# A change to a kernel

A Trainium2 kernel in raw Bass. Each change is traced through the code before it is run; then its result is given, and at the end why.

## The inputs

The reference program's inputs, by name, type and shape:

~~~text
x: float32 [4, 128, 512]
ctx_768: float32 [4, 2048, 384]
mask_BxS_bf1: bool [4, 128]
mask_BxS2_bf1: bool [4, 2048]
L0_xattn_Wq: float32 [512, 128]
L0_xattn_Wk: float32 [384, 128]
L0_xattn_Wv: float32 [384, 512]
L0_xattn_W_film_in: float32 [512, 1024]
L0_xattn_b_film_in: float32 [1024]
L0_xattn_W_film_out: float32 [512, 1024]
L0_xattn_b_film_out: float32 [1024]
L0_xattn_g_norm_in: float32 [512]
L0_xattn_b_norm_in: float32 [512]
L0_xattn_g_norm_out: float32 [512]
L0_xattn_b_norm_out: float32 [512]
L0_xattn_g_ffn: float32 [512]
L0_xattn_b_ffn: float32 [512]
L0_xattn_W1: float32 [512, 2048]
L0_xattn_b1: float32 [2048]
L0_xattn_W2: float32 [2048, 512]
L0_xattn_b2: float32 [512]
L0_xattn_log_dt: float32 [512]
L0_xattn_A_re: float32 [512, 64]
L0_xattn_A_im: float32 [512, 64]
L0_xattn_C_re: float32 [512, 64]
L0_xattn_C_im: float32 [512, 64]
L0_xattn_D_skip: float32 [512]
L0_xattn_mod_gate: float32 []
L0_attn_Wq: float32 [512, 512]
L0_attn_Wk: float32 [512, 512]
L0_attn_Wv: float32 [512, 512]
L0_attn_Wo: float32 [512, 512]
L0_ffn_gate_w: float32 [16, 512]
L0_ffn_w1: float32 [16, 512, 1024]
L0_ffn_w2: float32 [16, 1024, 512]
~~~

## The kernel

This version passes the check below. Parts that the changes do not touch are left out, as marked.

~~~python
import math
from contextlib import ExitStack
import numpy as np
import concourse.bass as bass
from concourse import mybir
P = 128
B, T, D = 4, 128, 512
G, DV = 2048, 384
XH, DH = 4, 32
TOPK = 32
NCH = 32
NST = 64
HID = 4 * D
NH = 16
E, F, CAP = 16, 1024, 80
KD = D // P
KV = DV // P
GC, GT = G // 512, G // P
NT = B * XH
LA, LB = 8, 16
SCALE = 1.0 / math.sqrt(DH)
EPS = 1e-5
MASKED = -1.0e30
TAKEN = -3.0e38
ROUND = float(1.5 * 2 ** 23)
TWO_PI = 6.283185
NSLOT = E * CAP
# ... lines 28 to 35 stand in the diff
VECS = ("b2", "g_out", "b_out")
QKV_BANK = (6, 7, 6, 7, 0, 1, 2, 3, 6, 7, 0, 1)
# ... lines 38 to 44 stand in the diff
    _at += _w
NCONST = _at
NEAR = CONST["fxa"][0]
def shape_constants():
    c = np.zeros((P, NCONST), np.float32)
    def put(name, a):
        at, w = CONST[name]
        c[:, at:at + w] = a
    s = np.arange(P)[:, None].astype(np.float64)
    f = np.arange(P)[None, :].astype(np.float64)
    ang = 2 * np.pi * s * f / (2 * P)
    nyq = (-1.0) ** np.arange(P)
    put("ident", np.eye(P))
    put("fxa", np.cos(ang))
    fxb = -np.sin(ang)
    put("fkb", fxb)
    fxb = fxb.copy(); fxb[:, 0] = nyq
    put("fxb", fxb)
    fkp = np.cos(ang); fkp[:, 0] = nyq
    put("fkp", fkp)
    w = np.where(np.arange(P) == 0, 1.0, 2.0)[:, None] / (2 * P)
    put("ga", w * np.cos(ang.T))
    gb = -w * np.sin(ang.T)
    gb[0, :] = nyq / (2 * P)
    put("gb", gb)
    q = np.arange(P)
    put("causal", np.where(q[None, :] > q[:, None], MASKED, 0.0))
# ... lines 72 to 78 stand in the diff
    put("sign", 2 * top - 1)
    put("mhalf", -0.5)
    put("one", 1.0)
    put("sel", (q[:, None] % B == np.arange(B)[None, :]).astype(float))
    put("spare", NSLOT + P * np.arange(2 * B)[None, :] + q[:, None])
    return c
def sums_until(i):
    return 3 * (i // XH) + max(i % XH, 1)
def build(nc, I, out, xrows, yrows, kdram):
    fp32, bf16, u32, u8 = mybir.dt.float32, mybir.dt.bfloat16, mybir.dt.uint32, mybir.dt.uint8
    ALU, ACT, AX = mybir.AluOpType, mybir.ActivationFunctionType, mybir.AxisListType
    ctx = ExitStack()
    with ctx:
# ... lines 92 to 97 left out
        S_ = Sems()
        X = sb("X", [P, B, D])
        XT = sb("XT", [P, B, D])
        TT = sb("TT", [P, KD, D])
# ... lines 102 to 137 left out
        PR = sb("PR", [P, B, E])
# ... lines 139 to 141 left out
        OH = sb("OH", [P, B, 2, E])
        PICK = sb("PICK", [P, B, E], bf16)
        TRIB = sb("TRIB", [P, P], bf16)
        RK = sb("RK", [P, B, E])
        RT = sb("RT", [P, B, E])
# ... lines 147 to 152 left out
        GWT = sb("GWT", [P, KD, E])
        SCU = sb("SCU", [P, B, 2], u32)
        SC2 = sb("SC2", [P, B, 2])
# ... lines 156 to 162 left out
        AR = sb("AR", [P, AR_W])
        def at(off, *shape):
            n = int(np.prod(shape))
            assert off + n <= AR_W
            v = AR[:, off:off + n]
            if len(shape) == 2:
                v = v.rearrange("p (a b) -> p a b", b=shape[1])
            elif len(shape) == 3:
                v = v.rearrange("p (a b c) -> p a b c", b=shape[1], c=shape[2])
            return v
# ... lines 173 to 176 left out
        W = [at(23552, G), X[:, :, :].rearrange("p b d -> p (b d)")]
        DS = TT[:, :, :].rearrange("p k d -> p (k d)")
# ... lines 179 to 181 left out
        SA = [at(31744 + 512 * n, D) for n in range(4)] + [CCT[:, n, :] for n in range(3)] \
            + [TT[:, n, :] for n in range(3)] + [at(31744 + 512 * n, D) for n in range(2)]
# ... lines 184 to 201 left out
        CTT, XL = at(15360, KD, B * T), at(17408, B, D)
# ... lines 203 to 212 left out
        ZRO = at(5632, D)
        XG = at(15872, NXC, D)
        XET = at(8192, KD, NSLOT + TAIL)
        EW = [at(0, 2, KD * F), at(29696, 2, KD * F), at(21504, 2, KD * F)]
        EW1 = [w.rearrange("p a (k n) -> p a k n", k=KD) for w in EW]
        EW2 = [w.rearrange("p a (k n) -> p a k n", k=F // P) for w in EW]
        GA = at(15872, B, 2, D)
        H, HTL = CCT[:, 0:2, :].rearrange("p a b -> p (a b)"), CCT[:, 2, :]
        HT = TT[:, 0:2, :].rearrange("p a (b c) -> p (a b) c", c=P)
        HTT = TT[:, 2, :].rearrange("p (a b) -> p a b", b=P)
# ... lines 223 to 228 stand in the diff
            o, w = CONST[name]
            return CST[0:rows, o:o + w]
        ident = c("ident")
        PS = ctx.enter_context(nc.psum_tensor("PS", [P, 8, 512], fp32))
        block = ctx.enter_context(nc.Block())
        class Chain:
            def __init__(self, eng, name):
                self.eng, self.sem, self.n = eng, S_[name], 0
            def __call__(self, ins):
                self.n += 1
# ... lines 239 to 241 left out
        def _(eng):
            def load(dst, src, sem):
                eng.dma_start(dst, src).then_inc(S_[sem], 16)
            ctxv = I["ctx"].rearrange("b (j p) d -> b p j d", p=P)
            cxtv = I["ctxT"].rearrange("b (j p) g -> b p j g", p=P)
            def load_ctxT(n):
                b, k = divmod(n, GC)
                load(CXT[n if n < 4 else n % 2], cxtv[b, :, :, k * 512:k * 512 + 512],
                     f"ld_cxt{n if n < 4 else n % 2}")
            def load_ctx(b):
                for k in range(GC):
                    load(CTX[:, 4 * k:4 * k + 4, :], ctxv[b, :, 4 * k:4 * k + 4, :], f"ld_ctx{k}")
            load(X[:, :, :], I["x"].rearrange("b t d -> t b d"), "ld_x")
            load(CST[:, 0:NEAR], I["consts"][:, 0:NEAR], "ld_c")
            load(WK[:, :, :], I["Wk"].rearrange("(k p) n -> p k n", p=P), "ld_wk")
            load_ctxT(0)
            load(WQ[:, :, :], I["Wq"].rearrange("(k p) n -> p k n", p=P), "ld_w")
            load_ctxT(1)
            load(MU8[:, :].rearrange("p g -> p g"),
# ... lines 261 to 266 left out
            for n, a in ((2, "C_re"), (3, "C_im")):
                for half in (0, NST):
                    load(ABC[half:half + NST, n, :], I[a], "ld_cf")
            load(CST[:, NEAR:NCONST], I["consts"][:, NEAR:NCONST], "ld_far")
            load(TM8[:, :], I["mask_x"], "ld_small")
            load(MG[:, :], I["mod_gate"].partition_broadcast(P), "ld_small")
            load(DSK[:, :], I["D_skip"], "ld_small")
            load(B1[:, :], I["b1"], "ld_small")
            load(GWT[:, :, :], I["gate_w"].rearrange("(k p) e -> p k e", p=P), "ld_small")
            load(GFF[:, :], I["g_ffn"], "ld_small")
            load(BFF[:, :], I["b_ffn"], "ld_small")
            eng.wait_ge(S_["zero"], 1)
            eng.dma_start(xrows[0:NSLOT, :].rearrange("(c p) d -> p c d", p=P),
                          ZRO.unsqueeze(1).broadcast_to([P, NXC, D])).then_inc(S_["st_zero"], 16)
# ... lines 281 to 295 left out
            for k in range(KD):
                load(WFI[k], I["W_film_in"][k * P:(k + 1) * P, :], "ld_wfi")
            load(G_IN, I["g_in"].partition_broadcast(P), "ld_vin")
            load(B_IN, I["b_in"].partition_broadcast(P), "ld_vin")
            eng.wait_ge(S_["s_ps"], GC * NPH)
            load(WV[:, :, :], I["Wv"].rearrange("(k p) n -> p k n", p=P), "ld_wv")
# ... lines 302 to 304 left out
            for v, a in ((BFI, "b_film_in"), (BFO, "b_film_out")):
                load(v.rearrange("p a b -> p (a b)"), I[a].partition_broadcast(P), "ld_bf")
            eng.wait_ge(S_["masked"], NT - 2)
            for k in range(2):
                load(WFO[k], I["W_film_out"][k * P:(k + 1) * P, :], "ld_wfo")
            eng.wait_ge(S_["masked"], NT)
            for k in range(2, KD):
                load(WFO[k], I["W_film_out"][k * P:(k + 1) * P, :], "ld_wfo")
            kv = kdram.rearrange("(g d) (a m) -> (d a) g m", d=16, m=LB)
            eng.wait_ge(S_["diag"], 4)
            eng.dma_start(kv, RD).then_inc(S_["st_k"], 16)
            eng.wait_ge(S_["st_k"], 16)
            load(KRAW, kdram.rearrange("(k p) l -> p k l", p=P), "ld_k")
            eng.wait_ge(S_["added"], 3 * B)
            load(X[:, :, :], I["x"].rearrange("b t d -> t b d"), "ld_x")
            eng.wait_ge(S_["cc_ps"], B)
            load(W1[:, :, :], I["W1"].rearrange("(k p) n -> p k n", p=P), "ld_w1")
            eng.wait_ge(S_["ct_ps"], KD + 1)
            for n in VECS:
                load(VEC[n], I[n].partition_broadcast(P), "ld_vec")
            eng.wait_ge(S_["x3"], B)
            load(W2[:, :, :], I["W2"].rearrange("(k p) n -> p k n", p=P), "ld_w2")
            eng.wait_ge(S_["f1_ps"], HID // P)
            for n, a in enumerate(("Aq", "Ak", "Av", "Ao")):
                load(WTR[:, n, :, :], I[a].rearrange("(k p) n -> p k n", p=P), f"ld_attn{n}")
            w1v = I["w1"].rearrange("e (k p) n -> e p k n", p=P)
            w2v = I["w2"].rearrange("e (k p) n -> e p k n", p=P)
            def load_half(s):
                for x in range(2):
                    if s in UP:
                        load(EW1[s % 3][:, x, :, :], w1v[2 * UP.index(s) + x], f"ld_e{s % 3}")
                    else:
                        load(EW2[s % 3][:, x, :, :], w2v[2 * DOWN.index(s) + x], f"ld_e{s % 3}")
            eng.wait_ge(S_["f2_ps"], B)
            load_half(0)
            eng.wait_ge(S_["av_ps"], 4)
            load_half(1)
            eng.wait_ge(S_["o_ps"], B)
            load_half(2)
# ... lines 344 to 350 stand in the diff
                else:
                    eng.wait_ge(S_["m2_ps"], DOWN.index(s - 3) + 1)
                load_half(s)
            for b in range(B):
                eng.wait_ge(S_["fin"], b + 1)
                eng.dma_start(out[b], X[:, b, :]).then_inc(S_["st_out"], 16)
            eng.wait_ge(S_["st_out"], 16 * B)
        @block.gpsimd
        def _(eng):
            link = Chain(eng, "pool_chain")
            def rstd(n, lo=0, hi=B):
                eng.wait_ge(S_["var"], n)
                eng.tensor_tensor(RS[:, lo:hi], VE[:, lo:hi], c("mhalf")[:, lo:hi], ALU.pow).then_inc(S_["rstd"], 1)
# ... lines 364 to 387 left out
            def magnitudes(q):
# ... lines 389 to 391 left out
                for lo, hi in ((0, NST), (NST, 0)):
                    eng.dma_start(PW[hi:hi + NST], PM[lo:lo + NST]).then_inc(S_["swap"], 16)
# ... lines 394 to 403 left out
            def gains(b):
                eng.wait_ge(S_["xn"], b + 1)
                link(eng.tensor_tensor(XL[:, b, :], XL[:, b, :], G_IN, ALU.mult))
                eng.tensor_tensor(XL[:, b, :], XL[:, b, :], B_IN, ALU.add).then_inc(S_["xlg"], 1)
            def ratios():
                are, aim, cr, ci = (ABC[:, n, :] for n in range(4))
                tt, ts = eng.tensor_tensor, eng.tensor_scalar
# ... lines 411 to 421 left out
            def coefficients():
                tt, ts = eng.tensor_tensor, eng.tensor_scalar
                mul, add, sub = ALU.mult, ALU.add, ALU.subtract
                eng.wait_ge(S_["s4"], 4)
                link(ts(SA[6], SA[5], 1.0, None, add))
                link(tt(SA[4], SA[6], SA[4], mul))
                link(tt(SA[2], SA[2], SA[2], mul))
                link(ts(SA[2], SA[2], -2.0, None, mul))
# ... lines 430 to 436 left out
                link(ts(A1, SA[2], c("sign"), 1.0, mul, mul))
# ... lines 438 to 444 left out
            eng.tensor_scalar(SELB[:, :], c("sel"), 1.0, None, ALU.mult).then_inc(S_["selb"], 1)
# ... lines 446 to 448 left out
            eng.tensor_tensor(RS2[:, :], VE2[:, :], c("mhalf"), ALU.pow).then_inc(S_["rstd"], 1)
# ... lines 450 to 468 left out
            eng.wait_ge(S_["gate"], 4)
# ... lines 470 to 472 left out
            eng.tensor_scalar(IDB[:, :], ident, 1.0, None, ALU.mult).then_inc(S_["maskb"], 1)
# ... lines 474 to 476 left out
                rstd(4 + b, b, b + 1)
            for b in range(B):
                rstd(8 + 2 * b, b, b + 1)
                rstd(9 + 2 * b, b, b + 1)
            for b in range(B):
                rstd(16 + b, b, b + 1)
            eng.wait_ge(S_["st_zero"], 16)
            eng.wait_ge(S_["slots"], 1)
            for b in range(B):
                for k in range(2):
# ... lines 487 to 493 stand in the diff
                for k in range(2):
                    eng.indirect_dma_start(GA[:, b, k, :], None, yrows, bass.IndirectOffsetOnAxis(
                        ap=SLU[:, b, k:k + 1], axis=0)).then_inc(S_[f"ld_g{b}"], 16)
        @block.scalar
        def _(eng):
            link = Chain(eng, "act_chain")
            def columns(b, bank, ps, done):
                eng.wait_ge(S_[ps], b + 1)
                eng.activation(TT[:, :, b * T:(b + 1) * T], PS[:, bank, :].rearrange("p (a b) -> p a b", b=T),
                               ACT.Copy).then_inc(S_[done], 1)
            def context_keys(b, chunks):
                for k in chunks:
# ... lines 506 to 509 left out
                    eng.activation(KT[b % 2][:, k * 512:(k + 1) * 512], PS[:, 4 + n % 2, :], ACT.Copy)\
                       .then_inc(S_["kt_sb"], 1)
            def scores(m, chunks):
                for k in chunks:
                    n = GC * m + k
                    eng.wait_ge(S_["s_ps"], n + 1)
                    for j in range(2):
# ... lines 517 to 519 left out
                        eng.activation(SC[i % NSC][:, k * 512:(k + 1) * 512], PS[:, 2 * (k % 2) + j, :], ACT.Copy)\
                           .then_inc(S_["s_sb"], 1)
            def exponentials(m):
                eng.wait_ge(S_["topk"], m + 1)
                pair = [(i, V32[:, i % 4, :], SM[:, i % 4, :]) for i in (2 * m, 2 * m + 1)]
                for i, v, a in pair:
                    link(eng.activation(a[:, 0:1], v[:, 0:1], ACT.Copy, scale=-SCALE))
# ... lines 527 to 537 left out
            def attended_rows(b, part):
                for k in part:
# ... lines 540 to 542 left out
                    eng.activation(AT[:, 4 * k:4 * k + 4, :], PS[:, 5 + k % 2, :]
                                   .rearrange("p (a b) -> p a b", b=P), ACT.Copy).then_inc(S_["at_sb"], 1)
            def attended(b):
                eng.wait_ge(S_["cc_ps"], b + 1)
                eng.activation(CC[:, :], PS[:, 6, 0:DV], ACT.Copy, scale=TM[:, b:b + 1]).then_inc(S_["cc_sb"], 1)
                eng.wait_ge(S_["cct_ps"], b + 1)
                eng.activation(CCT[:, :, b * T:(b + 1) * T], PS[:, 6, 0:DV].rearrange("p (a b) -> p a b", b=P),
                               ACT.Copy).then_inc(S_["cct_sb"], 1)
            def lag_turns(q):
# ... lines 552 to 554 left out
                for k in range(LA):
                    eng.activation(ZA[:, :, k], ut, ACT.Identity, bias=c("off1"), scale=float(LB * k))
            def step_turns(q):
                ut = UT[:, q * P:(q + 1) * P]
                for k in range(LB):
                    last = eng.activation(ZT[:, k, :], ut, ACT.Identity, bias=c("off1"), scale=float(k))
                last.then_inc(S_["turn"], 1)
            def powers(q):
# ... lines 563 to 566 left out
                eng.preload_act_table_set("natural_log_exp_and_others")
# ... lines 568 to 573 left out
            def text_columns(b, bank):
                eng.wait_ge(S_["tr_ps"], b + 1)
                eng.activation(TT[:, :, b * T:(b + 1) * T], PS[:, bank, :].rearrange("p (a b) -> p a b", b=T),
                               ACT.Copy).then_inc(S_["tr_sb"], 1)
# ... lines 578 to 588 left out
            eng.activation(QT[:, 0:T], PS[:, 6, 0:T], ACT.Copy).then_inc(S_["q_sb"], 1)
# ... lines 590 to 601 left out
            eng.preload_act_table_set("natural_log_exp_and_others")
            for m in range(NPH + 1):
# ... lines 604 to 606 left out
                if late:
# ... lines 608 to 617 left out
                    if q == 3:
# ... lines 619 to 621 left out
                        for b in range(B):
                            eng.activation(XL[:, b, :], XT[:, b, :], ACT.Identity, bias=NB2[:, b:b + 1],
                                           scale=RS2[:, b:b + 1]).then_inc(S_["xn"], 1)
                else:
# ... lines 626 to 632 left out
                    if m == 0:
# ... lines 634 to 636 left out
                        eng.activation(QT[:, T:B * T], PS[:, 6, T:B * T], ACT.Copy).then_inc(S_["q_sb"], 1)
                    if m == 2:
                        eng.wait_ge(S_["ld_small"], 16 * 7)
                        link(eng.activation(TM[:, :], TM8[:, :], ACT.Copy))
# ... lines 641 to 646 left out
            for k in range(KD):
                eng.wait_ge(S_["ct_ps"], k + 1)
                eng.activation(CTT[:, k, 0:3 * T], PS[:, k, 0:3 * T], ACT.Copy, scale=MG[:, 0:1])\
                   .then_inc(S_["ct_sb"], 1)
            eng.wait_ge(S_["ld_bf"], 32)
            for v in (BFI, BFO):
                eng.activation(v[:, 0, :], v[:, 0, :], ACT.Identity, bias=c("one"), scale=MG[:, 0:1])\
                   .then_inc(S_["gate"], 1)
                eng.activation(v[:, 1, :], v[:, 1, :], ACT.Copy, scale=MG[:, 0:1]).then_inc(S_["gate"], 1)
# ... lines 656 to 658 left out
            eng.activation(KTD[:, :], PS[:, 5, :], ACT.Copy).then_inc(S_["ktd"], 1)
            eng.wait_ge(S_["ct_ps"], KD + 1)
            eng.activation(CTT[:, :, 3 * T:B * T], PS[:, 0, :].rearrange("p (a b) -> p a b", b=T),
                           ACT.Copy, scale=MG[:, 0:1]).then_inc(S_["ct_sb"], 1)
            eng.wait_ge(S_["spec_ps"], 1)
            for dst, bank in ((KA, 4), (KP, 5), (KB, 7)):
                eng.activation(dst[:, :], PS[:, bank, :], ACT.Copy).then_inc(S_["spec"], 1)
            def ffn_columns(b):
                eng.wait_ge(S_["th_ps"], b + 1)
                for k in range(KD):
                    last = eng.activation(TT[:, k, b * T:(b + 1) * T], PS[:, 5, k * P:(k + 1) * P], ACT.Identity,
# ... lines 670 to 678 left out
            for b in range(3):
                columns(b, 4 + b % 2, "ta_ps", "ta_sb")
            for n in range(12):
                if n == 3:
                    columns(3, 5, "ta_ps", "ta_sb")
                eng.wait_ge(S_["qkv_ps"], n + 1)
                dst = VA[:, n, :] if n < 3 else QA[:, n - 3, :] if n < 7 else KS[:, n - 7, :] if n < 11 else VA[:, 3, :]
                eng.activation(dst, PS[:, QKV_BANK[n], :], ACT.Copy).then_inc(S_["qkv_sb"], 1)
            eng.preload_act_table_set("natural_log_exp_and_others")
            def row_reciprocals(u):
                eng.wait_ge(S_["av_ps"], u + 1)
# ... lines 690 to 693 left out
            for u in range(4):
                for j in range(4):
                    n = 4 * u + j
                    eng.wait_ge(S_["a_shift"], n + 1)
                    eng.activation(PB[:, j, :], PB[:, j, :], ACT.Exp, scale=SCALE).then_inc(S_["a_exp"], 1)
                if u:
                    row_reciprocals(u - 1)
                for j in range(4):
                    n = 4 * u + j
                    eng.wait_ge(S_["pt_ps"], n + 1)
                    if u and j == 0:
# ... lines 705 to 715 stand in the diff
                    eng.wait_ge(S_["ht_ps"], 3 * m)
                eng.activation(H[:, 0:512], PS[:, 4, :], ACT.Gelu).then_inc(S_["h_sb"], 1)
                eng.activation(H[:, 512:1024], PS[:, 5, :], ACT.Gelu).then_inc(S_["h_sb"], 1)
                eng.activation(HTL, PS[:, 6, :], ACT.Gelu).then_inc(S_["h_sb"], 1)
            pair_gelu(0)
            for m in range(NPAIR):
                if m + 1 < NPAIR:
                    pair_gelu(m + 1)
                y, yt, st = Y[m % 2], YT[m % 2], f"st_y{m % 2}"
                eng.wait_ge(S_["m2_ps"], m + 1)
                if m >= 2:
                    eng.wait_ge(S_[st], 16 * 6 * (m // 2))
                eng.activation(y, PS[:, m % 2, :], ACT.Copy).then_inc(S_["y_sb"], 1)
                eng.activation(yt, PS[:, 2, 0:256], ACT.Copy).then_inc(S_["y_sb"], 1)
                if m + 1 < NPAIR:
                    eng.wait_ge(S_["y_sb"], 2 * (m + 1))
                    for x in range(2):
                        r = (2 * m + x) * CAP
                        eng.dma_start(yrows[r:r + ROWS, :], y[ROWS * x:ROWS * x + ROWS, :]).then_inc(S_[st], 16)
                        for n in range(2):
                            q = ROWS * x + 32 * n
                            eng.dma_start(yrows[r + ROWS:r + CAP, 256 * n:256 * n + 256], yt[q:q + TAIL, :])\
                               .then_inc(S_[st], 16)
        @block.vector
        def _(eng):
# ... lines 741 to 749 left out
            def normal(src, b, n, gain=None, bias=None, done=None):
                eng.wait_ge(S_["rstd"], n)
                last = eng.tensor_scalar(XL[:, b, :], src[:, b, :], MV[:, b, 0:1], RS[:, b:b + 1],
                                         ALU.subtract, ALU.mult)
                if gain is not None:
                    link(last)
                    link(eng.tensor_tensor(XL[:, b, :], XL[:, b, :], gain, ALU.mult))
                    last = eng.tensor_tensor(XL[:, b, :], XL[:, b, :], bias, ALU.add)
                if done:
                    last.then_inc(S_[done], 1)
                else:
                    link(last)
            def exact(i):
# ... lines 763 to 769 left out
                exact_link(eng.tensor_scalar(XW, XW, TAKEN, None, ALU.is_equal))
# ... lines 771 to 795 left out
            def settle(m):
                for g in range(4):
                    last = eng.reduce_sum(FQ[:, g:g + 1], FL[32 * g:32 * g + 32, :], AX.X)
                link(last)
                link(eng.reduce_max(FT[:, 0:1], FQ[:, :], AX.X))
                link(eng.transpose(FTT[:, :], FT[:, :]))
                link(eng.reduce_max(FM[0:1, :], FTT[0:1, :], AX.X))
# ... lines 803 to 820 left out
            def diagonal(q):
                eng.wait_ge(S_["g_ps"], q + 1)
                m = c("diag").unsqueeze(1).broadcast_to([P, P, 4])
                link(eng.tensor_tensor(GD.rearrange("p (a b) -> p a b", b=4),
                                       PS[:, 7, :].rearrange("p (a b) -> p a b", b=4), m, ALU.mult))
                eng.reduce_sum(RD[:, GRPS * q:GRPS * (q + 1), :],
                               GD.rearrange("p (a b c) -> p a b c", b=LB, c=4), AX.X).then_inc(S_["diag"], 1)
            eng.wait_ge(S_["ld_x"], 16)
            first = stats(X, 0)
            count[0] += 1
            for b in range(1, B):
                link(eng.bn_stats(out=BN[:, b, :], in_=X[:, b, :]))
# ... lines 833 to 835 left out
            for b in range(B):
                eng.wait_ge(S_["rstd"], min(b, 1) + first)
                eng.tensor_scalar(XT[:, b, :], X[:, b, :], MV[:, b, 0:1], RS[:, b:b + 1],
# ... lines 839 to 849 left out
            tt, ts = eng.tensor_tensor, eng.tensor_scalar
            mul, add, sub = ALU.mult, ALU.add, ALU.subtract
            link(tt(UT, DTE[:, :], aim, mul))
            ts(UT, UT, 1.0 / (2 * math.pi), None, mul).then_inc(S_["ut"], 1)
            link(tt(AL, DTE[:, :], are, mul))
            eng.wait_ge(S_["ut"], 1)
            link(ts(SA[0], UT, 0.5, None, mul))
            link(ts(SA[1], SA[0], ROUND, -ROUND, add, add))
            link(tt(SA[2], SA[0], SA[1], sub))
            link(ts(SA[1], UT, ROUND, -ROUND, add, add))
# ... lines 860 to 863 left out
            link(ts(RDEN[:, :], RDEN[:, :], 0.5, None, mul))
# ... lines 865 to 885 left out
            def modulate(b):
                xl = XL[:, b, :]
# ... lines 888 to 890 left out
                link(tt(xl, xl, US, mul))
                link(tt(xl, PS[:, 1, :], xl, add))
                tt(xl, xl, BFI[:, 1, :], add).then_inc(S_["x2"], 1)
# ... lines 894 to 901 left out
            eng.wait_ge(S_["gate"], 4)
# ... lines 903 to 907 left out
            for b in range(B):
# ... lines 909 to 915 left out
                if b:
                    normal(XT, b - 1, 3 + b, done="xl")
# ... lines 918 to 928 left out
            normal(XT, 3, 7, done="xl")
# ... lines 930 to 932 left out
            for b in range(B):
# ... lines 934 to 936 left out
                normal(XT, b, stats(XT, b), VEC["g_out"], VEC["b_out"])
                link(tt(X[:, b, :], X[:, b, :], XL[:, b, :], add))
                normal(X, b, stats(X, b), done="xl")
            def shift(u):
                for j in range(4):
# ... lines 942 to 944 left out
                    link(eng.reduce_max(WM[:, j, :], s, AX.X))
                    if u:
                        eng.wait_ge(S_["pt_ps"], n - 3)
                    tt(PB[:, j, :].rearrange("p (a b) -> p a b", b=T), s,
                       WM[:, j, :].unsqueeze(2).broadcast_to([P, B, T]), sub).then_inc(S_["a_shift"], 1)
            shift(0)
            for u in range(4):
                if u + 1 < 4:
                    shift(u + 1)
                eng.wait_ge(S_["a_rec"], u + 1)
                tt(TT[:, u, :], PS[:, 6, :], ARC, mul).then_inc(S_["ao_sb"], 1)
                eng.wait_ge(S_["ao_sb"], u + 1)
            for b in range(B):
# ... lines 958 to 968 stand in the diff
            for k in range(2):
                link(tt(OH[:, :, k, :], c("expert").unsqueeze(1).broadcast_to([P, B, E]),
                        I8F[:, :, k:k + 1].broadcast_to([P, B, E]), ALU.is_equal))
            tt(PICK[:, :, :], OH[:, :, 0, :], OH[:, :, 1, :], add).then_inc(S_["pick"], 1)
            eng.wait_ge(S_["pick"], 1)
            eng.wait_ge(S_["rk_ps"], 1)
            link(eng.tensor_copy(RK[:, :, :], PS[:, 6, 0:B * E].rearrange("p (a b) -> p a b", b=E)))
            for k in range(2):
                link(tt(RT[:, :, :], RK[:, :, :], OH[:, :, k, :], mul))
                link(eng.reduce_sum(R2[:, :, k], RT[:, :, :], AX.X))
            link(ts(OKW[:, :, :], R2[:, :, :], float(CAP), None, ALU.is_lt))
            spare = c("spare").rearrange("p (a b) -> p a b", b=2)
            link(eng.scalar_tensor_tensor(out=SL[:, :, :], in0=I8F[:, :, :], scalar=float(CAP), in1=R2[:, :, :],
                                          op0=mul, op1=add))
            link(tt(SC2[:, :, :], SL[:, :, :], spare, sub))
# ... lines 984 to 989 stand in the diff
            link(tt(RT[:, :, :], RT[:, :, :], PICK[:, :, :], mul))
            link(ts(RT[:, :, :], RT[:, :, :], -1.0, None, add))
            link(tt(WS[:, :, 0], V8[:, :, 0], V8[:, :, 1], add))
            link(ts(WS[:, :, 0], WS[:, :, 0], 1e-6, None, add))
            link(eng.reciprocal(WS[:, :, 0], WS[:, :, 0]))
            link(tt(WT2[:, :, :], V8[:, :, 0:2], WS[:, :, 0:1].broadcast_to([P, B, 2]), mul))
            link(tt(WT2[:, :, :], WT2[:, :, :], OKW[:, :, :], mul))
            for x in range(2):
                link(ts(LW[:, :, :], I8F[:, :, :], float(E - 2 + x), None, ALU.is_equal))
                link(tt(LW[:, :, :], LW[:, :, :], WT2[:, :, :], mul))
                link(tt(LS[:, :, x], LW[:, :, 0], LW[:, :, 1], add))
                link(tt(WT2[:, :, :], WT2[:, :, :], LW[:, :, :], sub))
            link(eng.memset(OHT[0], 0.0))
            link(eng.memset(OHT[1], 0.0))
            for b in range(B):
                for x in range(2):
                    rank, w = RT[:, b, E - 2 + x:E - 1 + x], LS[:, b, x:x + 1]
                    link(ts(OHM[:, b, ROWS * x:ROWS * x + ROWS], c("slot")[:, 0:ROWS], rank, w, ALU.is_equal, mul))
                    for n in range(2):
                        q = ROWS * x + 32 * n
                        link(ts(OHT[n][:, b, q:q + TAIL], c("slot")[:, ROWS:CAP], rank, w, ALU.is_equal, mul))
# ... lines 1011 to 1021 stand in the diff
            for m in range(NPAIR):
                for n in range(XCH[m], XCH[m + 1]):
                    row_columns(n, GRP[m] + n - XCH[m])
                for j, dst in enumerate((HT[:, 0:4, :], HT[:, 4:8, :], HTT)):
                    g = GRP[m + 1] - 3 + j
                    eng.wait_ge(S_["ht_ps"], 3 * m + j + 1)
                    eng.tensor_copy(dst, PS[:, (3, 7)[g % 2], :].rearrange("p (a b) -> p a b", b=P))\
                       .then_inc(S_["tg_sb"], 1)
            for b in range(B):
                eng.wait_ge(S_[f"ld_g{b}"], 32)
                for k in range(2):
                    link(eng.scalar_tensor_tensor(out=X[:, b, :], in0=GA[:, b, k, :], scalar=WT2[:, b, k:k + 1],
                                                  in1=X[:, b, :], op0=mul, op1=add))
            for b in range(B):
                eng.wait_ge(S_["last_ps"], b + 1)
                tt(X[:, b, :], X[:, b, :], PS[:, (4, 5, 3, 7)[b], :], add).then_inc(S_["fin"], 1)
        @block.tensor
        def _(eng):
            mm = eng.matmul
            def tr(dst, src, rows=P, **kw):
                return eng.transpose(dst, src, c("ident", rows)[:, 0:rows])
# ... lines 1043 to 1047 left out
            def queries(lo, hi):
                eng.wait_ge(S_["tr_sb"], hi)
                for k in range(KD):
                    last = mm(PS[:, 6, lo * T:hi * T], WQ[:, k, :], TT[:, k, lo * T:hi * T],
                              start=k == 0, stop=k == KD - 1)
                last.then_inc(S_["q_ps"], 1)
            def columns(b, bank, xl, done):
                eng.wait_ge(S_["xl"], xl + b + 1)
                for k in range(KD):
                    last = tr(PS[:, bank, k * P:(k + 1) * P], XL[:, b, k * P:(k + 1) * P])
                last.then_inc(S_[done], 1)
            def context_keys(b, chunks):
                for k in chunks:
                    n = GC * b + k
                    slot = n if n < 4 else n % 2
                    eng.wait_ge(S_[f"ld_cxt{slot}"], 16 * (n // 2 if n >= 4 else 1) if slot < 2 else 16)
                    if n >= 2:
                        eng.wait_ge(S_["kt_sb"], n - 1)
                    for j in range(KV):
                        last = mm(PS[:, 4 + n % 2, :], WK[:, j, :], CXT[slot][:, j, :],
                                  start=j == 0, stop=j == KV - 1)
                    last.then_inc(S_["kt_ps"], 1)
            def scores(m, chunks):
# ... lines 1071 to 1073 left out
                for k in chunks:
# ... lines 1075 to 1078 left out
                    for j in range(2):
                        h = 2 * (m % 2) + j
                        r = slice(DH * h, DH * h + DH)
                        mm(PS[:, 2 * (k % 2) + j, :], QT[r, t], KT[b % 2][r, cols], start=True, stop=False)
                    for j in range(2):
                        h = 2 * (m % 2) + j
                        r = slice(DH * h, DH * h + B)
                        last = mm(PS[:, 2 * (k % 2) + j, :], SELB[r, b:b + 1].broadcast_to([B, P]), MROW[r, cols], start=False, stop=True)
# ... lines 1087 to 1098 left out
            def context_rows(b):
                eng.wait_ge(S_["at_sb"], 4 * (b + 1))
                for g in range(GT):
                    if g % 4 == 0:
                        eng.wait_ge(S_[f"ld_ctx{g // 4}"], 16 * (b + 1))
                    last = mm(PS[:, 6, 0:DV], AT[:, g, :], CTX[:, g, :], start=g == 0, stop=g == GT - 1)
# ... lines 1105 to 1110 left out
            def lags(q):
                eng.wait_ge(S_["powers"], q + 1)
                eng.wait_ge(S_["steps"], q + 1)
                if q:
                    eng.wait_ge(S_["diag"], q)
                for g in range(GRPS):
                    for j in range(4):
                        d = slice(16 * g + 4 * j, 16 * g + 4 * j + 4)
                        last = mm(PS[32 * j:32 * j + 32, 7, 64 * g:64 * g + 64],
# ... lines 1120 to 1163 left out
            def film(b, w, bank, sem):
                for j in range(2):
                    for k in range(KD):
                        last = mm(PS[:, bank + j, :], CTT[:, k, b * T:(b + 1) * T], w[k][:, j * D:(j + 1) * D],
# ... lines 1168 to 1177 left out
            def transform(b):
                eng.wait_ge(S_["x2"], b + 1)
                eng.wait_ge(S_["yf"], b)
                for n, m in enumerate(("fxa", "fxb")):
                    last = mm(PS[:, 2 + n, :], c(m), XL[:, b, :], start=True, stop=True)
                last.then_inc(S_["xf_ps"], 1)
            def inverse(b):
                eng.wait_ge(S_["yf"], b + 1)
                eng.wait_ge(S_["x3"], b)
                mm(PS[:, 4, :], c("ga"), U[0], start=True, stop=False)
                mm(PS[:, 4, :], c("gb"), U[2], start=False, stop=True).then_inc(S_["y_ps"], 1)
# ... lines 1189 to 1191 left out
            for k in range(KD):
                for j in range(KV):
                    last = mm(PS[:, k, 0:3 * T], WV[:, j, k * P:(k + 1) * P], CCT[:, j, 0:3 * T],
# ... lines 1195 to 1209 left out
            for k in range(KD):
                for j in range(KV):
                    last = mm(PS[:, 0, k * T:(k + 1) * T], WV[:, j, k * P:(k + 1) * P], CCT[:, j, 3 * T:B * T],
# ... lines 1213 to 1215 left out
            for m, bank in (("fxa", 4), ("fkp", 5), ("fkb", 7)):
                last = mm(PS[:, bank, :], c(m), KTD[:, :], start=True, stop=True)
# ... lines 1218 to 1223 left out
            for b in range(1, B):
# ... lines 1225 to 1231 left out
                columns(b - 1, 5, 0, "th_ps")
            def up(f, lo, hi):
                for k in range(KD):
                    last = mm(PS[:, f % 8, lo * T:hi * T], W1[:, k, f * P:(f + 1) * P], TT[:, k, lo * T:hi * T],
# ... lines 1236 to 1242 left out
            columns(3, 5, 0, "th_ps")
# ... lines 1244 to 1251 left out
            for b in range(B):
                for f in range(HID // P):
                    last = mm(PS[:, b, :], GEL[:, f, b * T:(b + 1) * T], W2[:, f, :], start=f == 0, stop=f == HID // P - 1)
                last.then_inc(S_["f2_ps"], 1)
                if b:
                    if b == 3:
                        eng.wait_ge(S_["ta_sb"], 1)
                    columns(b - 1, 4 + (b - 1) % 2, B, "ta_ps")
            def project(n):
                if n in QKV_LAST:
                    eng.wait_ge(S_["qkv_sb"], QKV_LAST[n] + 1)
                for k in range(KD):
                    if n < 3 or n == 11:
                        blk = slice(min(n, 3) * P, min(n, 3) * P + P)
                        last = mm(PS[:, QKV_BANK[n], :], TT[:, k, blk], WTR[:, 2, k, :], start=k == 0, stop=k == KD - 1)
                    else:
                        a, m = divmod(n - 3, 4)
                        last = mm(PS[:, QKV_BANK[n], :], WTR[:, a, k, m * P:(m + 1) * P], TT[:, k, :],
# ... lines 1270 to 1276 left out
            columns(3, 5, B, "ta_ps")
# ... lines 1278 to 1282 left out
            def block_scores(u):
                for j in range(4):
                    if u:
                        eng.wait_ge(S_["a_shift"], 4 * u - 3 + j)
                    mm(PS[:, j, :].rearrange("p (a b) -> p a b", b=T), IDB[:, :],
                       CMB[:, :].unsqueeze(1).broadcast_to([P, B, T]), start=True, stop=False)
                for b in range(B):
                    t = slice(b * T, (b + 1) * T)
                    for j in range(4):
                        r = slice(DH * j, DH * j + DH)
                        last = mm(PS[:, j, t], QA[r, u, t], KS[r, u, t], start=False, stop=b == B - 1)
# ... lines 1294 to 1304 left out
            def block_values(u):
# ... lines 1306 to 1308 left out
                for b in range(B):
                    t = slice(b * T, (b + 1) * T)
                    for j in range(4):
                        r, h = slice(DH * j, DH * j + DH), 4 * u + j
                        mm(PS[r, 6, t], VA[:, b, DH * h:DH * h + DH], PBT[:, j, t], start=True, stop=True)
                for j in range(4):
                    r = slice(DH * j, DH * j + DH)
                    last = mm(PS[r, 7, :], c("ones")[:, 0:DH], PBT[:, j, :], start=True, stop=True)
                last.then_inc(S_["av_ps"], 1)
            eng.wait_ge(S_["maskb"], 3)
            block_scores(0)
            for u in range(4):
                if u + 1 < 4:
                    block_scores(u + 1)
                block_transposes(u)
                block_values(u)
            eng.wait_ge(S_["ao_sb"], 4)
# ... lines 1326 to 1332 stand in the diff
            for b in range(B):
                for k in range(KD):
                    last = mm(PS[:, 4 + b, :], TT[:, k, b * T:(b + 1) * T], WTR[:, 3, k, :], start=k == 0, stop=k == KD - 1)
# ... lines 1336 to 1346 stand in the diff
                for j in range(b + 1):
                    last = mm(PS[:, 6, b * E:(b + 1) * E], TRIB[:, :] if j == b else ONEB[:, :], PICK[:, j, :],
                              start=j == 0, stop=j == b)
            last.then_inc(S_["rk_ps"], 1)
            def row_columns(n, g):
                eng.wait_ge(S_[f"ld_xg{n // 2}"], 16)
                if g >= 2:
                    eng.wait_ge(S_["tg_sb"], g - 1)
                for k in range(KD):
                    last = tr(PS[:, (3, 7)[g % 2], k * P:(k + 1) * P], XG[:, n, k * P:(k + 1) * P])
                last.then_inc(S_["xg_ps"], 1)
# ... lines 1358 to 1366 stand in the diff
                            x, at_ = q // 2, a + CAP * (q // 2) + 32 * (q % 2)
                            mm(PS[32 * q:32 * q + 32, 4 + j, :], XET[:, k, at_:at_ + 32],
                               w[:, x, k, 512 * j:512 * j + 512], start=k == 0, stop=k == KD - 1)
                for k in range(KD):
                    for q in range(4):
                        x, j, at_ = q // 2, q % 2, a + CAP * (q // 2) + ROWS
                        last = mm(PS[32 * q:32 * q + 32, 6, :], XET[:, k, at_:at_ + 32],
                                  w[:, x, k, 512 * j:512 * j + 512], start=k == 0, stop=k == KD - 1)
                last.then_inc(S_["m1_ps"], 1)
            def pair_down(m):
                w, s = EW2[DOWN[m] % 3], DOWN[m]
                eng.wait_ge(S_[f"ld_e{s % 3}"], 32 * (s // 3 + 1))
                eng.wait_ge(S_["tg_sb"], GRP[m + 1])
                if m:
                    eng.wait_ge(S_["y_sb"], 2 * m)
                for f in range(F // P):
                    for q in range(4):
                        mm(PS[32 * q:32 * q + 32, m % 2, :], HT[:, f, 32 * q:32 * q + 32], w[:, q // 2, f, :],
                           start=f == 0, stop=f == F // P - 1)
                for f in range(F // P):
                    for q in range(4):
                        x, n = q // 2, q % 2
                        at_ = ROWS * x + 32 * (f // 4)
# ... lines 1390 to 1404 stand in the diff
                eng.wait_ge(S_["h_sb"], 3 * (m + 1))
                for j in range(3):
                    g = GRP[m + 1] - 3 + j
                    eng.wait_ge(S_["tg_sb"], g - 1)
                    for f in range(4):
                        src = H[:, (4 * j + f) * P:(4 * j + f + 1) * P] if j < 2 else HTL[:, f * P:(f + 1) * P]
                        last = tr(PS[:, (3, 7)[g % 2], f * P:(f + 1) * P], src)
                    last.then_inc(S_["ht_ps"], 1)
                if m + 1 < NPAIR:
                    pair_up(m + 1)
                pair_down(m)
            eng.wait_ge(S_["y_sb"], 2 * NPAIR)
            for b in range(B):
                t, bank = slice(b * T, (b + 1) * T), (4, 5, 3, 7)[b]
                mm(PS[:, bank, :], OWM[:, t], Y[(NPAIR - 1) % 2], start=True, stop=False)
                mm(PS[:, bank, 0:256], OWT[0][:, t], YT[(NPAIR - 1) % 2], start=False, stop=False)
                mm(PS[:, bank, 256:512], OWT[1][:, t], YT[(NPAIR - 1) % 2], start=False, stop=True)\
# ... lines 1422 to 1432 left out
def kernel(**inputs):
# ... lines 1434 to 1458 left out
    yrows = nc.dram_tensor("expert_rows", (NSLOT - 2 * CAP, D), _mybir.dt.float32, kind="Internal").ap()
# ... lines 1460 to 1463 left out
~~~

## The check

Each version is built for the chip and then run in the instruction-level simulator with its race detector on. The run must end, and the outputs must be finite and agree with the reference within bounds. A version can fail by a data race, a semaphore race, a deadlock, NaN or inf, wrong values, a read of memory that it has not written, or a refusal by the build. The simulator fills memory that was never written with NaN and refuses most reads of bytes that still belong to an earlier tile.

## Change 1, to the kernel above

~~~diff
--- before.py
+++ after.py
@@ -28,8 +28,9 @@
 NROW = NSLOT + 2 * B * T
 NXC = NSLOT // P
 NPAIR, ROWS, TAIL = E // 2, 64, CAP - 64
-XCH = [min((2 * CAP * (m + 1) + TAIL - 1) // P + 1, NXC) for m in range(NPAIR)] + [NXC]
-GRP = [5 + 3 * m + XCH[m] - XCH[0] for m in range(NPAIR + 1)]
+FIRST = 2 * CAP + TAIL
+XCH = [1] + [min((2 * CAP * (m + 1) + TAIL - 1) // P + 1, NXC) for m in range(1, NPAIR)] + [NXC]
+GRP = [3 + 3 * m + XCH[m] - XCH[0] for m in range(NPAIR + 1)]
 UP = [max(2 * m - 1, 0) for m in range(NPAIR)]
 DOWN = [min(2 * m + 2, 2 * NPAIR - 1) for m in range(NPAIR)]
 NPH, NSC = NT // 2, 5
@@ -38,7 +39,7 @@
 QKV_LAST = {2: 0, 3: 1, 8: 2, 9: 3, 10: 4, 11: 5}
 CONST = {}
 _at = 0
-for _n, _w in [("ident", P), ("diag", 4), ("off1", 1), ("sign", 1), ("mhalf", 4), ("sel", B), ("one", 1), ("slot", CAP),
+for _n, _w in [("ident", P), ("diag", 4), ("off1", 1), ("sign", 1), ("mhalf", 4), ("sel", B), ("one", 1), ("slot", FIRST),
                ("expert", E), ("spare", 2 * B), ("fxa", P), ("fxb", P), ("fkp", P), ("fkb", P), ("ga", P), ("gb", P),
                ("causal", P), ("tri", P), ("ones", P)]:
     CONST[_n] = (_at, _w)
@@ -72,7 +73,7 @@
     put("tri", (q[:, None] < q[None, :]).astype(float))
     put("ones", 1.0)
     put("diag", (q[:, None] // LA % 4 == np.arange(4)[None, :]).astype(float))
-    put("slot", np.arange(CAP)[None, :])
+    put("slot", np.arange(FIRST)[None, :])
     put("expert", np.arange(E)[None, :])
     top = (q < NST).astype(float)[:, None]
     put("off1", 0.25 * top)
@@ -223,6 +224,7 @@
         YT = [TT[:, 3, 0:256], TT[:, 3, 256:512]]
         Y = [XT[:, 0, :], XT[:, 1, :]]
         OWM, OWT = XT[:, 2, :], [XT[:, 3, :], KA[:, :]]
+        OHF = at(13824, B, FIRST)
         OHM = KP[:, :].rearrange("p (a b) -> p a b", b=P)
         OHT = [v[:, :].rearrange("p (a b) -> p a b", b=P) for v in (KB, QT)]
         def c(name, rows=P):
@@ -344,7 +346,8 @@
             xgv = xrows[0:NSLOT, :].rearrange("(c p) d -> p c d", p=P)
             eng.wait_ge(S_["st_x"], 16 * 2 * B)
             for h in range(NXC // 2):
-                load(XG[:, 2 * h:2 * h + 2, :], xgv[:, 2 * h:2 * h + 2, :], f"ld_xg{h}")
+                lo = max(2 * h, 1)
+                load(XG[:, lo:2 * h + 2, :], xgv[:, lo:2 * h + 2, :], f"ld_xg{h}")
             for s in range(3, 2 * NPAIR):
                 if s - 3 in UP:
                     eng.wait_ge(S_["m1_ps"], UP.index(s - 3) + 1)
@@ -487,7 +490,7 @@
                     eng.indirect_dma_start(xrows, bass.IndirectOffsetOnAxis(ap=SCU[:, b, k:k + 1], axis=0),
                                            XL[:, b, :], None).then_inc(S_["st_x"], 16)
             eng.wait_ge(S_["gslots"], 1)
-            eng.wait_ge(S_["xg_ps"], NXC)
+            eng.wait_ge(S_["xg_ps"], NXC - 1)
             eng.wait_ge(S_["st_y0"], 16 * 6 * (NPAIR // 2))
             eng.wait_ge(S_["st_y1"], 16 * 6 * (NPAIR // 2 - 1))
             for b in range(B):
@@ -705,11 +708,18 @@
                         eng.wait_ge(S_["av_ps"], u)
                     eng.activation(PBT[:, j, :], PS[:, 4 + j % 2, :], ACT.Copy).then_inc(S_["pt_sb"], 1)
             row_reciprocals(3)
+            eng.preload_act_table_set("sigmoid_and_others")
             for b in range(B):
                 columns(b, b % 2, "tm_ps", "tm_sb")
             eng.wait_ge(S_["lg_ps"], 1)
-            eng.activation(PR[:, :, :], PS[:, 2, 0:B * E].rearrange("p (a b) -> p a b", b=E),
-                           ACT.Sigmoid).then_inc(S_["probs"], 1)
+            eng.activation(PR[:, 0:3, :], PS[:, 2, 0:3 * E].rearrange("p (a b) -> p a b", b=E), ACT.Sigmoid)\
+               .then_inc(S_["probs"], 1)
+            eng.wait_ge(S_["lg_ps"], 2)
+            eng.activation(PR[:, 3, :], PS[:, 3, 0:E], ACT.Sigmoid).then_inc(S_["probs"], 1)
+            for j in range(2):
+                eng.wait_ge(S_["first_ps"], j + 1)
+                eng.activation(XET[:, 2 * j:2 * j + 2, 0:FIRST], PS[:, j, 0:2 * FIRST]
+                               .rearrange("p (a b) -> p a b", b=FIRST), ACT.Copy).then_inc(S_["first_sb"], 1)
             def pair_gelu(m):
                 eng.wait_ge(S_["m1_ps"], m + 1)
                 if m:
@@ -958,11 +968,9 @@
                 eng.wait_ge(S_["o_ps"], b + 1)
                 link(tt(X[:, b, :], X[:, b, :], PS[:, 4 + b, :], add))
                 stats(X, b)
-                if b:
-                    normal(X, b - 1, 15 + b, done="xl")
-            normal(X, 3, 19, done="xl")
-            eng.wait_ge(S_["probs"], 1)
-            for b in range(B):
+                normal(X, b, 16 + b, done="xl")
+            for b in range(B):
+                eng.wait_ge(S_["probs"], 1 + b // 3)
                 link(eng.max(V8[:, b, :], PR[:, b, :]))
                 link(eng.max_index(I8[:, b, :], V8[:, b, :], PR[:, b, :]))
             link(eng.tensor_copy(I8F[:, :, :], I8[:, :, 0:2]))
@@ -984,6 +992,11 @@
             link(tt(SC2[:, :, :], SC2[:, :, :], OKW[:, :, :], mul))
             link(tt(SC2[:, :, :], SC2[:, :, :], spare, add))
             eng.tensor_copy(SCU[:, :, :], SC2[:, :, :]).then_inc(S_["slots"], 1)
+            eng.wait_ge(S_["av_ps"], 4)
+            for b in range(B):
+                link(ts(OHF[:, b, :], c("slot"), SC2[:, b, 0:1], None, ALU.is_equal))
+                eng.scalar_tensor_tensor(out=OHF[:, b, :], in0=c("slot"), scalar=SC2[:, b, 1:2], in1=OHF[:, b, :],
+                                         op0=ALU.is_equal, op1=add).then_inc(S_["ohf"], 1)
             link(ts(SL[:, :, :], SL[:, :, :], float(NSLOT - 2 * CAP - 1), None, ALU.min))
             eng.tensor_copy(SLU[:, :, :], SL[:, :, :]).then_inc(S_["gslots"], 1)
             link(ts(RT[:, :, :], RK[:, :, :], 1.0, None, add))
@@ -1011,11 +1024,10 @@
             link(eng.memset(XET[:, :, NSLOT:NSLOT + TAIL], 0.0))
             eng.memset(EV3[:, :], 0.0).then_inc(S_["ohl"], 1)
             def row_columns(n, g):
-                eng.wait_ge(S_["xg_ps"], n + 1)
-                eng.tensor_copy(XET[:, :, n * P:(n + 1) * P], PS[:, (3, 7)[g % 2], :]
-                                .rearrange("p (a b) -> p a b", b=P)).then_inc(S_["tg_sb"], 1)
-            for n in range(2):
-                row_columns(n, n)
+                lo = max(n * P, FIRST)
+                eng.wait_ge(S_["xg_ps"], n)
+                eng.tensor_copy(XET[:, :, lo:(n + 1) * P], PS[:, (3, 7)[g % 2], :]
+                                .rearrange("p (a b) -> p a b", b=P)[:, :, lo - n * P:P]).then_inc(S_["tg_sb"], 1)
             for n, dst in enumerate((OWM, OWT[0], OWT[1])):
                 eng.wait_ge(S_["ow_ps"], n + 1)
                 eng.tensor_copy(dst, PS[:, (3, 7)[n % 2], :]).then_inc(S_["tg_sb"], 1)
@@ -1326,7 +1338,7 @@
             def gate(b):
                 eng.wait_ge(S_["tm_sb"], b + 1)
                 for k in range(KD):
-                    last = mm(PS[:, 2, b * E:(b + 1) * E], TT[:, k, b * T:(b + 1) * T], GWT[:, k, :],
+                    last = mm(PS[:, 2 + b // 3, b % 3 * E:(b % 3 + 1) * E], TT[:, k, b * T:(b + 1) * T], GWT[:, k, :],
                               start=k == 0, stop=k == KD - 1)
                 return last
             eng.wait_ge(S_["ld_small"], 16 * 7)
@@ -1336,11 +1348,12 @@
                 last.then_inc(S_["o_ps"], 1)
                 if b >= 2:
                     columns(b - 2, b % 2, 2 * B, "tm_ps")
-            for b in range(2, B):
-                eng.wait_ge(S_["tm_sb"], b - 1)
-                columns(b, b % 2, 2 * B, "tm_ps")
-                gate(b - 2)
-            gate(2)
+            eng.wait_ge(S_["tm_sb"], 1)
+            columns(2, 0, 2 * B, "tm_ps")
+            for b in range(B - 1):
+                last = gate(b)
+            last.then_inc(S_["lg_ps"], 1)
+            columns(3, 1, 2 * B, "tm_ps")
             gate(3).then_inc(S_["lg_ps"], 1)
             eng.wait_ge(S_["pick"], 1)
             for b in range(B):
@@ -1358,9 +1371,11 @@
             def pair_up(m):
                 w, a, s = EW1[UP[m] % 3], 2 * m * CAP, UP[m]
                 eng.wait_ge(S_[f"ld_e{s % 3}"], 32 * (s // 3 + 1))
-                eng.wait_ge(S_["tg_sb"], GRP[m] - 3 if m else 2)
                 if m:
+                    eng.wait_ge(S_["tg_sb"], GRP[m] - 3)
                     eng.wait_ge(S_["h_sb"], 3 * m)
+                else:
+                    eng.wait_ge(S_["first_sb"], 2)
                 for j in range(2):
                     for k in range(KD):
                         for q in range(4):
@@ -1390,15 +1405,22 @@
                         last = mm(PS[32 * q:32 * q + 32, 2, 0:256], HTT[:, f % 4, at_:at_ + 32],
                                   w[:, x, f, 256 * n:256 * n + 256], start=f == 0, stop=f == F // P - 1)
                 last.then_inc(S_["m2_ps"], 1)
-            for n in range(2):
-                row_columns(n, n)
+            eng.wait_ge(S_["ohf"], B)
+            for j in range(2):
+                for x in range(2):
+                    k = 2 * j + x
+                    for b in range(B):
+                        last = mm(PS[:, j, x * FIRST:(x + 1) * FIRST], XL[:, b, k * P:(k + 1) * P], OHF[:, b, :],
+                                  start=b == 0, stop=b == B - 1)
+                last.then_inc(S_["first_ps"], 1)
+            pair_up(0)
             eng.wait_ge(S_["ohl"], 1)
             for n, src in enumerate((OHM, OHT[0], OHT[1])):
-                eng.wait_ge(S_["tg_sb"], n + 1)
+                if n == 2:
+                    eng.wait_ge(S_["tg_sb"], 1)
                 for b in range(B):
                     last = tr(PS[:, (3, 7)[n % 2], b * P:(b + 1) * P], src[:, b, :])
                 last.then_inc(S_["ow_ps"], 1)
-            pair_up(0)
             for m in range(NPAIR):
                 for n in range(XCH[m], XCH[m + 1]):
                     row_columns(n, GRP[m] + n - XCH[m])
~~~

### Trace

1. Hunks in order.
 - Constants: `FIRST` = 160+16 = 176. `XCH` and `GRP` are rebuilt, and "slot" widens from 80 to 176 columns.
 - `OHF = at(13824, B, FIRST)`: a new view of the arena.
 - Sync queue: the `XG` loads skip chunk 0 (`lo = max(2 * h, 1)`).
 - Pool: the `xg_ps` wait drops to `NXC - 1`.
 - Scalar: a table preload, sigmoid in two parts (banks 2 and 3, `probs` to 2), and two copies of banks 0 and 1 into `XET[:, :, 0:FIRST]` (`first_sb`).
 - Vector: `normal` directly after `stats`, and `probs` waited in two steps.
 - Vector: one-hot writes to `OHF` (`ohf`).
 - Vector: `row_columns` clipped at `FIRST`, and the two early calls removed.
 - Tensor: gate outputs go to banks 2 and 3, and `lg_ps` rises to 2.
 - Tensor: `pair_up(0)` waits `first_sb`.
 - Tensor: new products `XL` by `OHF` in banks 0 and 1 (`first_ps`), with `pair_up(0)` moved before the `OWM` transposes.

2. Counts. `XCH` = [1, 3, 4, 6, 7, 8, 9, 10, 10]. `GRP[0]` = 3, `GRP[1]` = 3+3+2 = 8, `GRP[2]` = 3+6+3 = 12. The three `OWM`/`OHT` groups are 0, 1, 2 in banks 3, 7, 3. For m=0, chunks 1 and 2 are groups 3 and 4, and the `H` transposes are groups 5, 6, 7. Group 2 waits `tg_sb` 1, and group 3 waits `tg_sb` 2 because bank 7 held group 1. For m=7, `XCH[7]` = `XCH[8]` = 10, so no chunk is left. Chunks 1 to 9 give nine `xg_ps` increments, which matches `eng.wait_ge(S_["xg_ps"], NXC - 1)`; the vector wait `n` for chunk n also matches. The counts close.

3. Coverage of `XET`. `pair_up(0)` reads up to 80+64+32 = 176 columns, exactly `FIRST`. `pair_up(1)` starts at 160 and ends at 336. Columns 160 to 175 come from `first_sb`; 176 to 383 come from chunks 1 and 2 with lo = max(128, 176) = 176. It waits `tg_sb` `GRP[1] - 3` = 5, which is three weight groups plus two chunks. No column lacks a writer.

4. Gate and normalisation. Does the earlier `normal(X, b, 16 + b)` deadlock? The removed code used 15+b for row b-1, and 19 for row 3, so the same numbers are kept. Pool's `rstd(16 + b, b, b + 1)` needs only `var` from `stats(X, b)`, which precedes it. On tensor, `columns(2, 0, ...)` waits `tm_sb` 1, so bank 0 is drained. `gate(1)` waits `tm_sb` 2 before `columns(3, 1, ...)` rewrites bank 1. `gate(2)` waits `tm_sb` 3 and then raises `lg_ps` to 1. The scalar engine reaches `lg_ps` after four `tm` copies, and the fourth needs only `columns(3, ...)`, which is issued after `lg_ps`. Nothing circles. Gates 0 to 2 share bank 2, but each group finishes before the next `start`, so the clearing of written bits that the PSUM page of the Trainium skill describes does no harm.

5. Banks of the new products. Bank j receives 2*176 = 352 columns, below 512. The group x=1 starts after x=0 has ended. Banks 0 and 1 last held `tm` data, and `gate(3)` waited `tm_sb` 4 earlier on the same queue. `pair_up(0)` rewrites 4, 5, 6: the vector reads of 4 and 5 precede its `xl`, and the read of bank 6 into `RK` is linked before `ohf`, for which tensor waits. Bank 3 under `OWM` was read by the sigmoid before `probs` 2, on which `ohl` depends. These close.

6. Arena space. `XET` is 8192 to 8192+4*1296 = 13376. `OHF` is 13824 to 14528. `EW[0]` ends at 8192; `EW[1]` and `EW[2]` start at 29696 and 21504. `XG` starts at 15872. `OHF` is free of these. Who held 13824 before is in lines left out; the added `eng.wait_ge(S_["av_ps"], 4)` addresses some earlier reader.

7. The new reader of `XL`. The products take `XL[:, b, k * P:(k + 1) * P]` as the stationary operand, after `eng.wait_ge(S_["ohf"], B)`. `XL` is `at(17408, B, D)`, columns 17408 to 19455. `XG = at(15872, NXC, D)` is 15872 to 20991. Chunk n starts at 15872+512n, so chunk 3 is 17408 to 17919, exactly `XL[:, 0, :]`. Chunks 4, 5, 6 are `XL[:, 1..3, :]`. The question is whether the loads of chunks 3 to 6 wait for these products.

8. The loads' waits. The sync queue prints `eng.wait_ge(S_["st_x"], 16 * 2 * B)` and then the loop of loads. For h=1, lo=2 and chunks 2 and 3 are written; h=2 writes 4 and 5; h=3 writes 6 and 7. `st_x` is raised by the eight scatters from `XL`, which Pool issues after `st_zero` and `slots`. That wait covers the scatters' reads of `XL`, not by itself the products'. The printed sync lines before it wait `f2_ps`, `av_ps` 4 and `o_ps`, all raised before the products.

9. Could the order follow through another chain? `slots` is raised by `eng.tensor_copy(SCU[:, :, :], ...)` before the eight `OHF` instructions on vector. After it, scatters and loads go by Pool and the sync queue, while `ohf` goes by vector to tensor. `first_ps` is awaited by the scalar engine alone, and `first_sb` by tensor alone. Neither is awaited by sync or Pool before the loads. In the passing code the last tensor reads of `XL` were the `tm` transposes, which `probs` and so `slots` followed; the new reads fall outside that chain.

10. Is timing a shield? The SBUF page of the Trainium skill puts engine reads and DMA writes on separate ports that do not contend, and the DMA page names the completion semaphore as the ordering available. The DMA may usually land late, since the scatters cost microseconds, but that orders nothing. The tensor reads of `XL` and the DMA writes of chunks 3 to 6 are unordered on the same bytes.

11. Remaining places. Skipping chunk 0 leaves `ld_xg0` at one load of 16, which the row wait meets. `OHF[:, b, :]` is written through a linked `ts` before the fused instruction reads it. `SC2` is linked before use. Each part of `PR` has its own `probs` wait. Nothing else fails in the printed lines.

12. Weighing. The one fault is the missing order between the `first_ps` products' reads of `XL` and the loads into `XG` over it. It stands on every schedule as a missing edge, so the race detector should report it even if the values come out right. The forecast is a data race in SBUF.

Verdict before the run: it fails with a data race (chance of passing: 5 in 100).

### Result

The version failed with a data race.

~~~text
RaceCondition: Single-core race (core 0)
WRITE(AR) without proper synchronization with prior op READ(AR) which is PE instruction #1078, but this WRITE is only synchronized with PE instructions through #1077. The current op is SDMA packets on HWDGE queue of SP (qSPDynamicHW) engines 0,1,2,3,4,5,6,7,8,9,10,11,12,13,14,15 (#82 on engine 0).
Prior Instruction I-5109 :  PE Matmult wait:S[ohf]>=4 out=[dt.float32@PS_set:[[4096, 128], [1, 176]]] in=[dt.float32@AR_set+13824:[[37888, 128], [1, 176]], dt.float32@AR_set+17408:[[37888, 128], [1, 128]]] start_tensor_calc=True stop_tensor_calc=False tile_size=(128, 128) tile_position=(0, 0) 
Current Instruction I-169 :  SP DMACopy out=[dt.float32@AR_set+16896:[[37888, 128], [512, 2], [1, 512]]] in=[dt.float32@token_rows_set+131072:[[512, 128], [65536, 2], [1, 512]]] queue=qSPDynamicHW mode=Copy oob_is_err=True cce_op=AluOpType.bypass single_packet=False ant_dge_precooked=True  update:S[ld_xg1]+=16
~~~

## Trying a fix

Steps 7 to 9 found this: PE #1078 reads `AR`+17408, which is `XL[:, 0, :]`, while the `ld_xg1` load writes two 512-column rows from 16896, chunks 2 and 3. The sync queue must wait for both `first_ps` increments before h=1; chunk 1 ends at 16895 and needs no wait.

~~~diff
--- before.py
+++ after.py
@@ -348,4 +348,6 @@
             for h in range(NXC // 2):
                 lo = max(2 * h, 1)
+                if h == 1:
+                    eng.wait_ge(S_["first_ps"], 2)
                 load(XG[:, lo:2 * h + 2, :], xgv[:, lo:2 * h + 2, :], f"ld_xg{h}")
             for s in range(3, 2 * NPAIR):
~~~

`first_ps` reaches 2 only after the last product has read `XL`, so loads of chunks 2 to 9 all follow the reads. No circle arises: the products need `ohf` and `XL`, and no row load, and tensor issues them before `pair_up(0)`. The remaining risk is a hidden second race, chiefly over `OHF` at 13824 or the scalar writes into `XET`, whose earlier holders are partly in left-out lines. The printed orders there look closed. Chance of passing: 86 in 100.

The patched version passed the check.

The run confirms that, in the simulator, the added wait leaves no race and no deadlock; the patched version was not run on a chip. The patch cures the fault and keeps every part of the change. It gives up overlap of the products with the load of chunk 2 and of chunks 7 to 9, none of which touch `XL`; splitting the h=1 load would free chunk 2. The forecast's doubt about `OHF` and `XET` rested on left-out lines.

## Why change 1 failed

The deciding rule comes from the message and the code: a write needs an edge after an earlier read of the same bytes. Before the change, the last printed PE reads of `XL` were the `tm` transposes, which `probs`, `slots` and so `st_x` followed. A chip is exposed too, since only semaphores order engines, as the Trainium skill states; a load landing early would overwrite `XL`. Not run.

The trace in hindsight. The forecast was right, and by the true cause. Steps 7 to 9 decided it. Step 6 left the earlier holder of column 13824 to lines left out; the patched version keeps `OHF` there, so the simulator raises no objection. Step 10's remark that the DMA "may usually land late" is a guess. The patched version also settles, for the simulator, the counts of step 2, the bank reuse of step 5 and the reordered gate of step 4.

To carry over. When a change adds a late reader of a buffer whose bytes a later DMA load reuses, follow the load's own waits back and see that one of them comes after the new reader, not only after the old ones.
